# A change to a kernel

A Trainium2 kernel in raw Bass. Each change is traced through the code before it is run; then its result is given, and at the end why.

## The inputs

The reference program's inputs, by name, type and shape:

~~~text
x: float32 [2048, 256]
adj: int32 [2048, 2048]
L0_gnn_W: float32 [256, 256]
L1_gnn_W_nb: float32 [256, 256]
L1_gnn_b_nb: float32 [256]
L1_gnn_W_line: float32 [256, 256]
L1_gnn_b_line: float32 [256]
L2_gnn_W: float32 [256, 256]
L2_gnn_attn: float32 [512, 1]
L3_gnn_WQ: float32 [256, 256]
L3_gnn_WK: float32 [256, 256]
L3_gnn_WV: float32 [256, 256]
L3_gnn_we: float32 [1, 32]
L3_gnn_be: float32 [1]
~~~

## The kernel

This version passes the check below. Parts that the changes do not touch are left out, as marked.

~~~python
from contextlib import ExitStack
import numpy as np
import concourse.bass as bass
from concourse import mybir
ALU = mybir.AluOpType
ACT = mybir.ActivationFunctionType
F32 = mybir.dt.float32
F16 = mybir.dt.float16
BF16 = mybir.dt.bfloat16
F8 = mybir.dt.float8e4
U8 = mybir.dt.uint8
U16 = mybir.dt.uint16
I32 = mybir.dt.int32
U32 = mybir.dt.uint32
AX_X = mybir.AxisListType.X
ABSMAX = bass.bass_isa.ReduceOp.absmax
P = 128
N, D, H = 2048, 256, 8
DH = D // H
T = N // P
K = D // P
CH = 512
C = N // CH
TC = CH // P
NEIGHBORS = 64
EPS = 1e-5
L0_EPS = 1e-8
NEG = -(2.0 ** 120)
SCALING = float(DH) ** -0.5
H_UP = 2.0 ** 11
W_UP = 2.0 ** 13
G_DOWN = 2.0 ** -18
UNIT_UP = 2.0 ** 13
E_UP = 2.0 ** 14
UNIT_DOWN = 0.5 / UNIT_UP ** 2
ABOVE_ONE = 1.0 + 2.0 ** -23
TINY = 2.0 ** -40
LN2 = float(np.log(2.0))
W0, WNB, WLINE, W2, WQ, WK, WV, WS, WE = range(9)
A_M = 0
A_MT = A_M + T * N
A_SG, A_K4 = A_MT, A_MT + 2 * H * N
A_G = A_MT + 2 * T * N
A_R3 = A_G + T * 2 * (D + 2) * 2
A_UB = A_R3 + 2 * K * N * 2
A_XB = A_UB + 4 * N
A_F = A_XB + 4 * N
A_X = A_F + 24576
A_W = A_X + T * D * 4
A_D = A_W + 16384
A_END = A_D + 2048
def adjacency_net(nc, x, adj, weights, attn, b_nb, b_line, we, be, out, stop):
    with ExitStack() as ctx:
        def sb(name, shape, dt):
            return ctx.enter_context(nc.sbuf_tensor(name, shape, dt))
        def sem(name):
            return ctx.enter_context(nc.semaphore(name))
        arena = sb("arena", [P, A_END], U8)
        SIZE = {F32: 4, F16: 2, BF16: 2, F8: 1, U8: 1, U16: 2, I32: 4, U32: 4}
# ... lines 60 to 76 left out
        G = at(A_G, [T, 2, D + 2], F16)
# ... lines 78 to 85 left out
        hn = [at(A_F + 8192 + 4096 * b, [2, TC, D], F16) for b in range(2)]
        hT = [at(A_F + 16384 + 4096 * b, [2, K, CH], F16) for b in range(2)]
        ident = sb("ident", [P, P], BF16)
        ident16 = sb("ident16", [P, P], F16)
# ... lines 90 to 106 left out
        psum = ctx.enter_context(nc.psum_tensor("psum", [P, 8, CH], F32))
        def tp(b, dt=F16):
            return psum[:, 2 * b:2 * b + 2, :].rearrange("p a b -> p (a b)").bitcast(dt)
# ... lines 110 to 113 left out
        def stage_end(eng, k):
            eng.drain().then_inc(barrier_sem, 1)
            eng.wait_ge(barrier_sem, 5 * k)
# ... lines 117 to 129 left out
        def load_sync(sp):
            for i, w in enumerate(weights):
                sp.dma_start(wraw[:, i], w.rearrange("(k p) o -> p k o", p=P)).then_inc(w_ld, 16)
            a = attn.rearrange("(a d) o -> (o a) d", a=2)
# ... lines 134 to 163 left out
        def load_tensor(pe):
            pe.wait_ge(consts_ok, 3)
            pe.sem_inc(tp_ok, 2)
            with pe.Fori(0, T // 2) as i:
                for b in range(2):
                    pe.wait_ge(bb_ok, i * 2 + b + 3)
                    pe.wait_ge(mt_ok, i * 2 + b + 1)
                    for j in range(T):
                        last = pe.transpose(tp(b, BF16)[:, P * j:P * j + P], bb[b][:, P * j:P * j + P], ident[:])
                    last.then_inc(tp_ok, 1)
        def load_scalar(act):
            act.sem_inc(mt_ok, 2)
            with act.Fori(0, T // 2) as i:
                for b in range(2):
                    act.wait_ge(tp_ok, i * 2 + b + 3)
                    act.sem_inc(gate, 1)
                    act.activation(no_edge_T[:, :, bass.ds(i * 256 + b * P, P)],
                                   tp(b, BF16).rearrange("p (j i) -> p j i", j=T), ACT.Copy, scale=NEG
                                   ).then_inc(mt_ok, 1)
        def load_vector(dve):
            count = [0]
            def step(ins):
                count[0] += 1
                ins.then_inc(wp, 1)
                dve.wait_ge(wp, count[0])
# ... lines 189 to 243 left out
        class Front:
            def __init__(self, name):
                self.stats = sem(name + "_stats")
                self.h_ok = sem(name + "_h")
                self.split_ok = sem(name + "_split")
                self.turned = sem(name + "_turned")
                self.hT_ok = sem(name + "_hT")
                self.lin_ok = sem(name + "_linear")
                self.post_a = sem(name + "_post_act")
                self.post_v = sem(name + "_post_dve")
                self.a0, self.std_ok = sem(name + "_a"), sem(name + "_std")
# ... lines 255 to 269 left out
                def split(g):
                    dve.wait_ge(self.h_ok, TC * (g + 1))
                    if g >= 2:
                        dve.wait_ge(self.turned, g - 1)
                    dve.tensor_copy(hn[g % 2][:, 0], h32[g % 2]).then_inc(self.split_ok, 1)
                    dve.wait_ge(self.split_ok, 2 * g + 1)
                    dve.tensor_tensor(hn[g % 2][:, 1], h32[g % 2], hn[g % 2][:, 0], ALU.subtract
                                      ).then_inc(self.split_ok, 1)
# ... lines 278 to 284 left out
            def scalar(self, act):
# ... lines 286 to 288 left out
                def relu(g):
                    if g >= 2:
                        act.wait_ge(self.split_ok, 2 * (g - 1))
                    for t in range(TC):
                        i = TC * g + t
                        act.activation(h32[g % 2][:, t], xs[:, i], ACT.Relu, scale=r2[:, i:i + 1],
                                       bias=nbias[:, i:i + 1]).then_inc(self.h_ok, 1)
                def turn(g):
                    act.wait_ge(self.turned, g + 1)
                    if g >= 2:
                        act.wait_ge(self.lin_ok, g - 1)
                    act.activation(hT[g % 2].rearrange("p a b c -> p (a b c)"), tp(g % 2), ACT.Copy
                                   ).then_inc(self.hT_ok, 1)
                relu(0)
# ... lines 303 to 314 left out
                def turn(g):
                    pe.wait_ge(self.split_ok, 2 * g + 2)
                    if g >= 2:
                        pe.wait_ge(self.hT_ok, g - 1)
                    for hl in range(2):
                        for k in range(K):
                            for t in range(TC):
                                c = ((hl * K + k) * TC + t) * P
                                last = pe.transpose(tp(g % 2)[:, c:c + P], hn[g % 2][:, hl, t, P * k:P * k + P],
                                                    ident16[:])
                    last.then_inc(self.turned, 1)
                def lin(g):
                    pe.wait_ge(self.hT_ok, g + 1)
                    self.linear(pe, g).then_inc(self.lin_ok, 1)
# ... lines 329 to 336 left out
        TERMS = ((0, 0), (0, 1), (1, 0))
        def product(pe, dst, lhs, rhs):
            n = 0
            for a, b in TERMS:
                for k in range(K):
                    last = pe.matmul(dst, lhs(a, k), rhs(b, k), start=(n == 0), stop=(n == len(TERMS) * K - 1))
                    n += 1
            return last
        def lin_bank(t):
            return psum[:, 4 + t, :]
        def linear_rows(w, n, front):
            def linear(pe, g):
                if g >= 1:
                    pe.wait_ge(front().post_a, front().copies * g)
                    if front().adds_to_x:
                        pe.wait_ge(front().post_v, front().adds_to_x * g)
                for t in range(TC):
                    last = product(pe, lin_bank(t)[:, 0:n], lambda hl, k: hT[g % 2][:, hl, k, P * t:P * t + P],
                                   lambda hl, k: w[:, hl, k, 0:n])
                return last
            return linear
# ... lines 358 to 367 left out
        def l0_post_act(act, g):
            f = fronts[0]
            act.wait_ge(f.lin_ok, g + 1)
            act.activation(gf[:, TC * g:TC * g + TC], psum[:, 4:8, 0:D], ACT.Copy, scale=G_DOWN).then_inc(f.post_a, 1)
        def l0_post_dve(dve, g):
            f = fronts[0]
            dve.wait_ge(f.post_a, g + 1)
            i = TC * g
            dve.tensor_copy(G[:, i:i + TC, 0, 0:D], gf[:, i:i + TC]).then_inc(f.post_v, 1)
            dve.wait_ge(f.post_v, 2 * g + 1)
            dve.tensor_tensor(G[:, i:i + TC, 1, 0:D], gf[:, i:i + TC], G[:, i:i + TC, 0, 0:D], ALU.subtract
                              ).then_inc(f.post_v, 1)
        def l0_unit_vector(dve):
# ... lines 381 to 394 left out
            dve.wait_ge(l0n, T + 5)
            dve.tensor_scalar(bcol, acol, -0.5 * float(np.log(L0_EPS)), None, ALU.add).then_inc(l0n, 1)
            for g in range(C):
                b = g % 2
# ... lines 399 to 434 left out
        def l0_unit_scalar(act):
            act.wait_ge(l0n, T + 1)
            act.activation(std, veps, ACT.Sqrt).then_inc(l0n_a, 1)
            act.activation(bcol, veps, ACT.Ln).then_inc(l0n_a, 1)
            for g in range(C):
                act.wait_ge(l0b_t, g + 1)
                act.activation(WhnT[:, :, :, CH * g:CH * g + CH], tp(g % 2).rearrange("p (a b c) -> p a b c", a=2, b=K),
                               ACT.Copy).then_inc(l0b_a, 1)
            for g in range(C):
                act.wait_ge(l0u, g + 1)
                act.wait_ge(l0b_v, 6 * C)
                act.activation(u_b[:, CH * g:CH * g + CH], psum[:, 4 + g, :], ACT.Copy).then_inc(l0u_a, 1)
        den = [at(A_F + 2048 * b, [CH], F32) for b in range(2)]
        sim = [at(A_F + 4096 + 2048 * b, [CH], F32) for b in range(2)]
        num = [at(A_F + 8192 + 2048 * b, [CH], F32) for b in range(2)]
        num_hl = [at(A_F + 12288 + 2048 * b, [2, CH], F16) for b in range(3)]
        el_tmp = at(A_F + 18432, [D + 2], F32)
        el_tmp2 = at(A_F + 18432 + 1040, [D], F32)
        el_tmp3 = at(A_F + 18432 + 2064, [D], F32)
        class Attention:
            def __init__(self, name):
                self.scores = sem(name + "_scores")
                self.den = sem(name + "_den")
                self.rec = sem(name + "_rec")
                self.sim = sem(name + "_sim")
                self.num = sem(name + "_num")
                self.hi = sem(name + "_hi")
                self.lo = sem(name + "_lo")
                self.summed = sem(name + "_summed")
                self.taken = sem(name + "_taken")
                self.ep = sem(name + "_epilogue")
                self.ep_a = sem(name + "_elu")
        A0 = Attention("l0")
        S_BANK = (4, 5, 6)
        def av_step(pe, A, c, j):
            n = c * T + j
            pe.wait_ge(A.lo, n + 4)
            if j == 0:
                pe.wait_ge(A.taken, c + 1)
            e = num_hl[j % 3]
            for t in range(TC):
                o = psum[:, t, 0:D + 1]
                pe.matmul(o, e[:, 0, P * t:P * t + P], G[:, j, 0, 0:D + 1], start=(j == 0), stop=False)
                pe.matmul(o, e[:, 0, P * t:P * t + P], G[:, j, 1, 0:D + 1], start=False, stop=False)
                last = pe.matmul(o, e[:, 1, P * t:P * t + P], G[:, j, 0, 0:D + 1], start=False, stop=(j == T - 1))
            last.then_inc(A.summed, 1)
        def l0_tensor(pe):
            A = A0
            pe.sem_inc(A.scores, 3)
            pe.sem_inc(A.summed, 3)
            with pe.Fori(0, C) as c:
                def scores(j):
                    pe.wait_ge(A.sim, c * T + j + 1)
                    dst = psum[:, S_BANK[j % 3], :]
                    pe.matmul(dst, ident[:], no_edge_T[:, j, bass.ds(c * CH, CH)], start=True, stop=False)
                    m = 0
                    for a, b in TERMS:
                        for k in range(K):
                            m += 1
                            last = pe.matmul(dst, WhnT[:, a, k, P * j:P * j + P], WhnT[:, b, k, bass.ds(c * CH, CH)],
                                             start=False, stop=(m == 3 * K))
                    last.then_inc(A.scores, 1)
# ... lines 497 to 502 left out
        def l0_scalar(act):
            A = A0
# ... lines 505 to 507 left out
            with act.Fori(0, C) as c:
                def den_(j):
                    act.wait_ge(A.sim, c * T + j + 2)
                    act.sem_inc(gate, 1)
                    act.activation(den[j % 2], u_b[:, bass.ds(c * CH, CH)], ACT.Tanh, bias=bcol[:, j:j + 1]
                                   ).then_inc(A.den, 1)
                den_(0)
# ... lines 515 to 524 left out
        def l0_vector(dve):
            A = A0
# ... lines 527 to 531 left out
                def lo_(j):
                    n = c * T + j
                    dve.wait_ge(A.hi, n + 4)
                    dve.tensor_tensor(num_hl[j % 3][:, 1], num[j % 2], num_hl[j % 3][:, 0], ALU.subtract
                                      ).then_inc(A.lo, 1)
# ... lines 537 to 560 left out
        class Spread:
            def __init__(self, name):
                self.diag, self.out, self.kept = sem(name + "_diag"), sem(name + "_out"), sem(name + "_kept")
            def vector(self, dve, col):
                for g in range(C):
                    if g >= 1:
                        dve.wait_ge(self.out, g)
                    for t in range(TC):
                        i = TC * g + t
                        dve.tensor_scalar(diag[:, t], ident32[:], col(i), None, ALU.mult).then_inc(self.diag, 1)
            def tensor(self, pe):
                for g in range(C):
                    pe.wait_ge(self.diag, TC * (g + 1))
                    for t in range(TC):
                        last = pe.matmul(psum[:, 4 + g, P * t:P * t + P], ones32[:], diag[:, t], start=True,
                                         stop=True)
                    last.then_inc(self.out, 1)
            def scalar(self, act, dst):
                for g in range(C):
                    act.wait_ge(self.out, g + 1)
                    act.activation(dst[:, CH * g:CH * g + CH], psum[:, 4 + g, :], ACT.Copy).then_inc(self.kept, 1)
        diag = at(A_F + 16384, [TC, P], F32)
        gfb = [at(A_UB + 4096 * b, [TC, D], F32) for b in range(2)]
# ... lines 584 to 587 left out
        def l1_load(sp):
            sp.dma_start(b_rows[:, 0], b_nb.partition_broadcast(P)).then_inc(b_ld, 16)
            sp.dma_start(b_rows[:, 1], b_line.partition_broadcast(P)).then_inc(b_ld, 16)
        def split_post_act(i):
            def post(act, g):
                f = fronts[i]
                act.wait_ge(f.lin_ok, g + 1)
                if g >= 2:
                    act.wait_ge(f.post_v, f.per_v * (g - 1))
                act.activation(gfb[g % 2], psum[:, 4:8, 0:D], ACT.Copy, scale=G_DOWN).then_inc(f.post_a, 1)
                if i == 2:
                    act.activation(s12[:, TC * g:TC * g + TC, :], psum[:, 4:8, D:D + 2], ACT.Identity,
                                   scale=kL[:, WS:WS + 1]).then_inc(f.post_a, 1)
            return post
# ... lines 602 to 630 left out
        def l1_scalar(act):
            act.sem_inc(e_ok, 2)
            act.sem_inc(ktc_ok, 2)
            def edges(t, b, n):
                act.wait_ge(run_ok, n + 1)
                act.sem_inc(gate, 1)
                act.activation(edge[b], no_edge[:, bass.ds(t, 1), :].rearrange("p a j -> p (a j)"), ACT.Copy,
                               scale=-1.0, bias=1.0).then_inc(e_ok, 1)
            with act.Fori(0, T // 2) as i:
                for b in range(2):
                    edges(i * 2 + b, b, i * 2 + b)
                for b in range(2):
                    n = i * 2 + b
                    act.wait_ge(kt_ok, n + 3)
                    act.wait_ge(agg_ok, n + 1)
                    act.activation(keepT[b].rearrange("p j i -> p (j i)"), tp(b, BF16), ACT.Copy
                                   ).then_inc(ktc_ok, 1)
        def l1_vector(dve):
            dve.memset(cap, float(NEIGHBORS)).then_inc(l1_c, 1)
            for b in range(2):
                dve.memset(run[b][:, 0:1], 0.0).then_inc(l1_c, 1)
# ... lines 652 to 655 left out
                def count(b):
                    n = i * 2 + b
                    dve.wait_ge(e_ok, n + 3)
                    dve.wait_ge(keep_ok, n + 1)
                    dve.tensor_tensor_scan(run[b][:, 1:N + 1], edge[b], cap, 0.0, ALU.add, ALU.min
                                           ).then_inc(run_ok, 1)
                    dve.wait_ge(run_ok, n + 3)
# ... lines 663 to 686 left out
        def l1_pool(pool):
            pool.sem_inc(keep_ok, 2)
            with pool.Fori(0, T // 2) as i:
                for b in range(2):
                    n = i * 2 + b
                    pool.wait_ge(run_ok, n + 3)
                    pool.wait_ge(kt_ok, n + 1)
                    nc.gpsimd.tensor_tensor(keep[b], run[b][:, 1:N + 1], run[b][:, 0:N], ALU.subtract
                                            ).then_inc(keep_ok, 1)
        def l1_tensor(pe):
            pe.sem_inc(kt_ok, 2)
            pe.sem_inc(agg_ok, 2)
            with pe.Fori(0, T // 2) as i:
# ... lines 700 to 706 left out
                for b in range(2):
# ... lines 708 to 710 left out
                    for j in range(T):
                        for hl in range(2):
                            last = pe.matmul(psum[:, 4 + b, 0:D], keepT[b][:, j], G[:, j, hl, 0:D],
                                             start=(j == 0 and hl == 0), stop=(j == T - 1 and hl == 1))
                    last.then_inc(agg_ok, 1)
        s2_b = at(A_UB, [N], F32)
# ... lines 717 to 736 left out
            def step(ins):
                count[0] += 1
                ins.then_inc(l2p, 1)
                dve.wait_ge(l2p, count[0])
# ... lines 741 to 751 left out
        def l2_pre_tensor(pe):
            spread_s2.tensor(pe)
            pe.wait_ge(spread_s2.kept, C)
            for j in range(T):
                for hl in range(2):
                    last = pe.matmul(psum[:, 0, 0:D + 1], ones16[:], G[:, j, hl, 0:D + 1],
                                     start=(j == 0 and hl == 0), stop=(j == T - 1 and hl == 1))
            last.then_inc(cs_ok, 1)
            spread_a.tensor(pe)
            pe.wait_ge(spread_a.kept, C)
            spread_b.tensor(pe)
        def l2_pre_scalar(act):
            spread_s2.scalar(act, s2_b)
            for t in range(T):
                if t >= 2:
                    act.wait_ge(mx_ok, t - 1)
                act.activation(mneg[t % 2], no_edge[:, t], ACT.Copy, scale=NEG).then_inc(mneg_ok, 1)
            act.wait_ge(cs_ok, 1)
            act.activation(colsum[:, 0:D + 1], psum[:, 0, 0:D + 1], ACT.Copy).then_inc(csk_ok, 1)
            spread_a.scalar(act, a_b)
            spread_b.scalar(act, b_b)
        A2 = Attention("l2")
        def l2_tensor(pe):
            pe.sem_inc(A2.summed, 3)
            with pe.Fori(0, C) as c:
                for j in range(T):
                    av_step(pe, A2, c, j)
        def l2_scalar(act):
            A = A2
            for s in (A.den, A.num, A.hi):
                act.sem_inc(s, 3)
            with act.Fori(0, C) as c:
                def fifth(j):
                    act.wait_ge(A.rec, c * T + j + 2)
                    act.sem_inc(gate, 1)
                    act.activation(den[j % 2], b_b[:, bass.ds(c * CH, CH)], ACT.Identity, bias=s2fifth[:, j:j + 1]
                                   ).then_inc(A.den, 1)
                fifth(0)
                fifth(1)
                for j in range(T):
                    n = c * T + j
                    act.wait_ge(A.sim, n + 4)
                    act.wait_ge(A.lo, n + 2)
                    act.activation(num[j % 2], sim[j % 2], ACT.Exp).then_inc(A.num, 1)
                    act.wait_ge(A.num, n + 4)
                    act.wait_ge(A.summed, n + 1)
                    act.activation(num_hl[j % 3][:, 0], num[j % 2], ACT.Copy, scale=E_UP).then_inc(A.hi, 1)
                    if j + 2 < T:
                        fifth(j + 2)
                for t in range(TC):
                    act.wait_ge(A.ep, c * 7 * TC + t * 7 + 7)
                    act.activation(el_tmp3, el_tmp2, ACT.Exp).then_inc(A.ep_a, 1)
        def l2_vector(dve):
            A = A2
            for s in (A.rec, A.sim, A.lo):
                dve.sem_inc(s, 3)
            dve.sem_inc(A.taken, 1)
            dve.sem_inc(A.ep, 2)
            with dve.Fori(0, C) as c:
                def lo_(j):
                    n = c * T + j
                    dve.wait_ge(A.hi, n + 4)
                    dve.scalar_tensor_tensor(num_hl[j % 3][:, 1], num[j % 2], E_UP, num_hl[j % 3][:, 0], ALU.mult,
                                             ALU.subtract).then_inc(A.lo, 1)
                for j in range(T):
                    n = c * T + j
                    dve.wait_ge(A.den, n + 4)
                    dve.wait_ge(A.num, n + 2)
                    dve.scalar_tensor_tensor(sim[j % 2], a_b[:, bass.ds(c * CH, CH)], s12[:, j, 1:2], den[j % 2],
                                             ALU.add, ALU.max).then_inc(A.rec, 1)
                    dve.wait_ge(A.rec, n + 4)
                    dve.tensor_tensor(sim[j % 2], sim[j % 2],
                                      no_edge_T[:, j, bass.ds(c * CH, CH)], ALU.add
                                      ).then_inc(A.sim, 1)
                    if j >= 1:
                        lo_(j - 1)
                lo_(T - 1)
                dve.wait_ge(A.summed, c * T + T + 3)
                for t in range(TC):
                    o = psum[:, t, 0:D + 1]
                    k0 = c * 7 * TC + t * 7 + 2
                    i = c * TC + t
                    dve.wait_ge(A.ep, k0)
                    dve.scalar_tensor_tensor(el_tmp[:, 0:D + 1], colsum[:, 0:D + 1], empty[:, bass.ds(i, 1)], o,
                                             ALU.mult, ALU.add).then_inc(A.ep, 1)
                    dve.wait_ge(A.ep, k0 + 1)
                    dve.reciprocal(tiny[:, 0:1], el_tmp[:, D:D + 1]).then_inc(A.ep, 1)
                    dve.wait_ge(A.ep, k0 + 2)
                    dve.tensor_scalar(tiny[:, 1:2], tiny[:, 0:1], kG[:, W2:W2 + 1], None, ALU.mult).then_inc(A.ep, 1)
                    dve.wait_ge(A.ep, k0 + 3)
                    dve.tensor_scalar(el_tmp[:, 0:D], el_tmp[:, 0:D], tiny[:, 1:2], None, ALU.mult
                                      ).then_inc(A.ep, 1)
                    dve.wait_ge(A.ep, k0 + 4)
                    dve.tensor_scalar(el_tmp2, el_tmp[:, 0:D], 0.0, None, ALU.min).then_inc(A.ep, 1)
                    dve.wait_ge(A.ep, k0 + 5)
                    dve.scalar_tensor_tensor(el_tmp[:, 0:D], el_tmp[:, 0:D], 0.0, xs[:, bass.ds(i, 1), :].rearrange(
                        "p a d -> p (a d)"), ALU.max, ALU.add).then_inc(A.ep, 1)
                    dve.wait_ge(A.ep, k0 + 6)
                    dve.wait_ge(A.ep_a, i + 1)
                    dve.scalar_tensor_tensor(xs[:, bass.ds(i, 1), :].rearrange("p a d -> p (a d)"), el_tmp3, -1.0,
                                             el_tmp[:, 0:D], ALU.add, ALU.add).then_inc(A.ep, 1)
                dve.wait_ge(A.ep, c * 7 * TC + 7 * TC + 2)
                dve.sem_inc(A.taken, 1)
        q_c = at(A_SG, [K, 2, N], F16)
        k_c = at(A_SG + 16384, [K, 2, N], F16)
        q4 = at(A_R3, [H, N], F16)
        k4 = at(A_K4, [H, N], F16)
        q_lin = sem("f3_qk_linear")
        vf = zline
        def l3_linear(pe, g):
            f = fronts[3]
            if g >= 1:
                pe.wait_ge(f.post_a, 3 * g)
            for w, bank in ((wsq, 4), (wsk, 6)):
                for d in range(K):
                    last = product(pe, psum[:, bank + d, :], lambda hl, k: w[:, hl, k, P * d:P * d + P],
                                   lambda hl, k: hT[g % 2][:, hl, k])
            last.then_inc(q_lin, 1)
            pe.wait_ge(f.post_a, 3 * g + 1)
            for t in range(TC):
                last = product(pe, psum[:, 4 + t // 2, D * (t % 2):D * (t % 2) + D],
                               lambda hl, k: hT[g % 2][:, hl, k, P * t:P * t + P], lambda hl, k: wsv[:, hl, k])
            return last
        def l3_post_act(act, g):
            f = fronts[3]
            act.wait_ge(q_lin, g + 1)
            if g >= 1:
                act.wait_ge(f.post_v, 6 * g)
            act.activation(gfb[0].rearrange("p t d -> p (t d)"), psum[:, 4:6, :].rearrange("p a b -> p (a b)"),
                           ACT.Copy, scale=-G_DOWN).then_inc(f.post_a, 1)
            act.activation(gfb[1].rearrange("p t d -> p (t d)"), psum[:, 6:8, :].rearrange("p a b -> p (a b)"),
                           ACT.Identity, scale=sc[:, 5:6], bias=wec[:, 0:1]).then_inc(f.post_a, 1)
            act.wait_ge(f.lin_ok, g + 1)
            act.activation(vf.rearrange("p t d -> p (t d)"), psum[:, 4:6, :].rearrange("p a b -> p (a b)"),
                           ACT.Copy, scale=G_DOWN).then_inc(f.post_a, 1)
        def l3_post_dve(dve, g):
            f = fronts[3]
            r = TC * g
            for i, (src, dst) in enumerate((
                    (gfb[0].rearrange("p t d -> p (t d)").rearrange("p (a b) -> p a b", a=K),
                     lambda hl: q_c[:, :, hl, CH * g:CH * g + CH]),
                    (gfb[1].rearrange("p t d -> p (t d)").rearrange("p (a b) -> p a b", a=K),
                     lambda hl: k_c[:, :, hl, CH * g:CH * g + CH]),
                    (vf, lambda hl: G[:, r:r + TC, hl, 0:D]))):
                dve.wait_ge(f.post_a, 3 * g + i + 1)
                dve.tensor_copy(dst(0), src).then_inc(f.post_v, 1)
                dve.wait_ge(f.post_v, 6 * g + 2 * i + 1)
                dve.tensor_tensor(dst(1), src, dst(0), ALU.subtract).then_inc(f.post_v, 1)
        x_save = nc.dram_tensor("x_save", (N, D), F32, kind="Internal").ap().rearrange("(t p) d -> p t d", p=P)
        lay_ld, lay_late, xs_ld = sem("l3_rows_laid"), sem("l3_rows_laid_late"), sem("l3_x_saved")
        qk_dram = nc.dram_tensor("qk_rows", (2, K, 2, P, N), F16, kind="Internal").ap()
        qk_saved = sem("l3_qk_saved")
        def rows_of_heads(eng, dst, which, k, r, hl, cols, done):
            eng.dma_start(dst[DH * r:DH * r + DH, 4 * k:4 * k + 4, cols],
                          qk_dram[which, k, hl, :, cols].rearrange("(h p) c -> p h c", p=DH)).then_inc(done, 16)
        def l3_lay_sync(sp):
            for g in range(C):
                cols = slice(CH * g, CH * g + CH)
                for i, c in ((1, k_c), (0, q_c)):
                    sp.wait_ge(fronts[3].post_v, 6 * g + (2, 4)[i])
                    for k in range(K):
                        sp.dma_start(qk_dram[i, k, :, :, cols].rearrange("l p c -> p l c"), c[:, k, :, cols]
                                     ).then_inc(qk_saved, 16)
                sp.wait_ge(qk_saved, 16 * 4 * (g + 1))
                for r in range(4):
                    rows_of_heads(sp, q4, 0, 0, r, r // 2, cols, lay_ld)
                    for k in range(K):
                        rows_of_heads(sp, k4, 1, k, r, r % 2, cols, lay_ld)
                if g == 0:
                    sp.dma_start(x_save, xs).then_inc(xs_ld, 16)
            sp.wait_ge(xs_ld, 16)
            sp.wait_ge(lay_ld, 16 * 12 * C)
        HB = 2 * CH
        SLOTS = [(0, 0)] + [s for h in range(1, H) for s in ((h, 0), (h - 1, 1))] + [(H - 1, 1)]
        FIRST, SECOND = ({h: SLOTS.index((h, q)) for h in range(H)} for q in range(2))
        m3 = [at(A_F + 8192 * b, [N], F32) for b in range(2)]
        hb = [at(A_F + 16384 + 4096 * b, [T, P], U16) for b in range(2)]
        bits = at(A_W, [N], U16)
        x_in = [at(A_W + 4096 + 1024 * b, [D], F32) for b in range(2)]
        res = [at(A_W + 6144 + 1024 * b, [D], F32) for b in range(2)]
        o_hi = at(A_W + 8192, [D], F32)
        ms = [at(o, [N], F32) for o in (A_X, A_X + 8192, A_W + 9216)]
        picks = [at(A_SG + 16384 * b, [H, N], F8) for b in range(2)]
        names = ("scores", "row_min", "picks", "packed", "bits", "unpacked", "values", "out_hi", "out",
                 "mask")
        sc_ok, tt_ok, sg_ok, pk_ok, pe_ok, up_ok, av_ok, oa_ok, od_ok, m3_ok = (
            sem("l3_" + n) for n in names)
        xt_ld, st_ok = [sem("l3_x0"), sem("l3_x1")], [sem("l3_stored0"), sem("l3_stored1")]
        gate_v, gate_t = sem("dve_gate"), sem("pe_gate")
        row_min = sb("row_min", [P, 2, H], F32)
        PS_OFF, MS_OFF = (0, 1), (0, 2)
        def ms_of(par, h):
            return (h + MS_OFF[par]) % 3
        def need(eng, s, v):
            if not isinstance(v, int) or v > 0:
                eng.wait_ge(s, v)
        def steps(eng, step):
            step(0, 0, 0)
            step(1, 0, 1)
            with eng.Fori(1, T // 2 - 1) as i:
                step(i * 2, i, 0)
                step(i * 2 + 1, i, 1)
            step(T - 2, T // 2 - 1, 0)
            step(T - 1, T // 2 - 1, 1)
            step(T, T // 2, 0)
            step(T + 1, T // 2, 1)
        def has(n, delay):
            return not isinstance(n, int) or 0 <= n - delay < T
        def l3_tensor(pe):
            def step(n, k, par):
                def scores(s):
                    h, q = SLOTS[s]
                    buf = (s + PS_OFF[par]) % 3
                    if isinstance(n, int) and n == 0 and q == 0 and h == H // 2:
                        pe.wait_ge(lay_late, 16 * 4)
                    if s >= 3:
                        need(pe, tt_ok, n * 16 + s - 2)
                    else:
                        old = max(o for o in range(13, 16) if (o + PS_OFF[1 - par]) % 3 == buf)
                        need(pe, tt_ok, n * 16 + old - 15)
                    for c in range(2):
                        last = pe.matmul(psum[:, 2 * buf + c, :], q4[:, h, bass.ds(n * P, P)],
                                         k4[:, h, HB * q + CH * c:HB * q + CH * c + CH], start=True, stop=True)
                    last.then_inc(sc_ok, 1)
                def pack(g):
                    need(pe, sg_ok, n * 8)
                    need(pe, pe_ok, n * 4 - 4 + g)
                    pe.sem_inc(gate_t, 1)
                    for kb in range(4):
                        for h in range(H):
                            j = 4 * g + kb
                            last = pe.matmul(psum[:, 6, P * kb:P * kb + P], picks[1 - par][:, h, P * j:P * j + P],
                                             head_bit[:, h], start=(h == 0), stop=(h == H - 1))
                    last.then_inc(pk_ok, 1)
                def values(d, h):
                    need(pe, up_ok, n * 8 - 8 * d + h + 1)
                    if h == 0:
                        need(pe, od_ok, n * 2 - 2 * d + 4)
                    for j in range(T):
                        last = pe.matmul(psum[:, 7, 64 * h:64 * h + 64], hb[h % 2][:, j].bitcast(F16),
                                         G[:, j, :, DH * h:DH * h + DH], start=(j == 0), stop=(j == T - 1))
                    last.then_inc(av_ok, 1)
                late = {s: h for s, h in zip(PE_VALUES_LATE, range(4, H))}
                early = {s: h for s, h in zip(PE_VALUES, range(4))}
                packs = {s: g for g, s in enumerate(PE_PACK)}
                for s in range(16):
                    if has(n, 0):
                        scores(s)
                    if s in late and has(n, 2):
                        values(2, late[s])
                    if s in packs and has(n, 1):
                        pack(packs[s])
                    if s in early and has(n, 1):
                        values(1, early[s])
            pe.wait_ge(lay_ld, 16 * 12 * C)
            steps(pe, step)
        PE_VALUES_LATE, PE_PACK, PE_VALUES = (0, 1, 2, 3), (4, 6, 8, 9), (12, 13, 14, 15)
        DVE_UNPACK, DVE_TAKE, ACT_MASK = (10, 11, 12, 13, 14, 15), 5, 6
        def l3_vector(dve):
            def step(n, k, par):
                def scan(s):
                    h, q = SLOTS[s]
                    buf = (s + PS_OFF[par]) % 3
                    need(dve, sc_ok, n * 16 + s + 1)
                    if q == 0:
                        if h >= 3:
                            need(dve, sg_ok, n * 8 + h - 2)
                        else:
                            old = max(o for o in range(5, 8) if ms_of(1 - par, o) == ms_of(par, h))
                            need(dve, sg_ok, n * 8 + old - 7)
                    else:
                        need(dve, tt_ok, n * 16 + FIRST[h] + 1)
                    if s == 0:
                        need(dve, m3_ok, n + 1)
                    dve.sem_inc(gate_v, 1)
                    part = slice(HB * q, HB * q + HB)
                    dve.tensor_tensor_reduce(ms[ms_of(par, h)][:, part],
                                             psum[:, 2 * buf:2 * buf + 2, :].rearrange("p a b -> p (a b)"),
                                             m3[par][:, part], 1.0, -0.5 * NEG if q == 0 else row_min[:, 0, h:h + 1],
                                             ALU.add, ALU.min, row_min[:, q, h:h + 1]).then_inc(tt_ok, 1)
                def unpack(d, h):
                    need(dve, pe_ok, n * 4 + 4 - 4 * d)
                    need(dve, av_ok, n * 8 - 8 * d + h - 1)
                    dve.tensor_scalar(hb[h % 2].rearrange("p j i -> p (j i)"), bits, 14 - h, 0x4000,
                                      ALU.logical_shift_left, ALU.bitwise_and).then_inc(up_ok, 1)
                def take():
                    need(dve, oa_ok, n - 1)
                    lo = psum[:, 7, :].rearrange("p (h a d) -> p h a d", h=H, a=2)[:, :, 1, :]
                    dve.scalar_tensor_tensor(o_hi.rearrange("p (h d) -> p h d", h=H), lo, sc[:, 6:7],
                                             o_hi.rearrange("p (h d) -> p h d", h=H), ALU.mult, ALU.add
                                             ).then_inc(od_ok, 1)
                def add_x():
                    need(dve, od_ok, n * 2 - 4 + 5)
                    need(dve, xt_ld[par], k * 16)
                    need(dve, st_ok[par], k * 16)
                    dve.tensor_tensor(res[par], o_hi, x_in[par], ALU.add).then_inc(od_ok, 1)
                if has(n, 2):
                    unpack(2, 6)
                    unpack(2, 7)
                for s in range(16):
                    if has(n, 0):
                        scan(s)
                    if s == DVE_TAKE and has(n, 2):
                        take()
                    if s == DVE_TAKE + 1 and has(n, 2):
                        add_x()
                    if s in DVE_UNPACK and has(n, 1):
                        unpack(1, DVE_UNPACK.index(s))
            dve.tensor_scalar(sc[:, 6:7], kG[:, WV:WV + 1], 1.0 / 16, None, ALU.mult).then_inc(l3c, 1)
            dve.tensor_scalar(sc[:, 7:8], bec[:], -1.0, None, ALU.mult).then_inc(l3c, 1)
            dve.wait_ge(l3c, 2)
            dve.sem_inc(od_ok, 4)
            steps(dve, step)
        l3c = sem("l3_const")
        def l3_scalar(act):
            def step(n, k, par):
                def sign(h):
                    need(act, tt_ok, n * 16 + SECOND[h] + 1)
                    if h == 0:
                        need(act, pk_ok, n * 4 - 4)
                    act.sem_inc(gate, 1)
                    act.activation(picks[par][:, h], ms[ms_of(par, h)], ACT.Sign, bias=row_min[:, 1, h:h + 1],
                                   scale=-1.0, saturate=False).then_inc(sg_ok, 1)
                def to_bits(g):
                    need(act, pk_ok, n * 4 - 4 + g + 1)
                    need(act, up_ok, n * 8 - 8)
                    act.activation(bits[:, CH * g:CH * g + CH], psum[:, 6, :], ACT.Copy, bias=float(2 ** H - 1)
                                   ).then_inc(pe_ok, 1)
                def mask(m):
                    if m > 1 or not isinstance(m, int):
                        act.wait_ge(tt_ok, m * 16 - 16)
                    act.sem_inc(gate, 1)
                    act.activation(m3[m % 2 if isinstance(m, int) else 1 - par],
                                   no_edge[:, bass.ds(m, 1), :].rearrange("p a j -> p (a j)"), ACT.Identity,
                                   scale=-NEG, bias=sc[:, 7:8]).then_inc(m3_ok, 1)
                if isinstance(n, int) and n == 0:
                    mask(0)
                for h in range(H):
                    if has(n, 0):
                        sign(h)
                    if h == ACT_MASK and has(n, -1):
                        mask(n + 1)
                    if h == 1 and has(n, 2):
                        need(act, av_ok, n * 8 - 8)
                        need(act, od_ok, n * 2 - 4 + 4)
                        hi = psum[:, 7, :].rearrange("p (h a d) -> p h a d", h=H, a=2)[:, :, 0, :]
                        act.activation(o_hi.rearrange("p (h d) -> p h d", h=H), hi, ACT.Identity, scale=sc[:, 6:7]
                                       ).then_inc(oa_ok, 1)
                    if 1 <= h <= 4 and has(n, 1):
                        to_bits(h - 1)
            act.wait_ge(l3c, 2)
            steps(act, step)
        def l3_sync(sp):
            for r in range(4):
                rows_of_heads(sp, q4, 0, 1, r, r // 2, slice(0, N), lay_late)
            sp.wait_ge(lay_late, 16 * 4)
            for s in st_ok:
                sp.sem_inc(s, 16)
            with sp.Fori(0, T // 2) as i:
                for par in range(2):
                    n = i * 2 + par
                    sp.wait_ge(od_ok, n * 2 + 2)
                    sp.dma_start(x_in[par], x_save[:, bass.ds(n, 1), :]).then_inc(xt_ld[par], 16)
                    sp.wait_ge(od_ok, n * 2 + 6)
                    sp.dma_start(out_t[:, bass.ds(n, 1), :], res[par]).then_inc(st_ok[par], 16)
            for s in st_ok:
                sp.wait_ge(s, 16 + 16 * (T // 2))
        fronts = {}
        def new_front(i, name, copies, adds_to_x, w, n, pa, pv, linear=None):
            f = Front(name)
            f.copies, f.adds_to_x = copies, adds_to_x
            f.post_act, f.post_dve = pa, pv
            f.linear = linear or linear_rows(w, n, lambda: fronts[i])
            fronts[i] = f
        new_front(0, "f0", 1, 0, ws0, D, l0_post_act, l0_post_dve)
        new_front(1, "f1", 1, 8, ws1, 2 * D, split_post_act(1), split_post_dve(1))
        new_front(2, "f2", 2, 0, ws2, D + 2, split_post_act(2), split_post_dve(2))
        new_front(3, "f3", 3, 0, None, 0, l3_post_act, l3_post_dve, l3_linear)
        fronts[1].per_v, fronts[2].per_v = 8, 2
        block = ctx.enter_context(nc.Block())
        def finish_sync(sp):
            sp.dma_start(out_t, xs).then_inc(x_ld, 16)
            sp.wait_ge(x_ld, 32)
        def restore_vector(dve):
            dve.wait_ge(dg, 2 * T + 1)
            with dve.Fori(0, T) as i:
                dve.tensor_scalar(no_edge_T_flat[:, bass.ds(i * (N + P), P)], diag_save[:, bass.ds(i, 1), :], NEG, None,
                                  ALU.mult).then_inc(dg, 1)
        def front_stage(i):
            return dict(vector=fronts[i].vector, scalar=fronts[i].scalar, tensor=fronts[i].tensor)
        stages = [
            dict(sync=load_sync, pool=load_pool, vector=load_vector, scalar=load_scalar, tensor=load_tensor),
            front_stage(0),
            dict(vector=l0_unit_vector, scalar=l0_unit_scalar, tensor=l0_unit_tensor),
            dict(vector=l0_vector, scalar=l0_scalar, tensor=l0_tensor),
            dict(sync=l1_load, vector=lambda e: (restore_vector(e), fronts[1].vector(e)), scalar=fronts[1].scalar,
                 tensor=fronts[1].tensor),
            dict(pool=l1_pool, vector=l1_vector, scalar=l1_scalar, tensor=l1_tensor),
            front_stage(2),
            dict(vector=l2_pre_vector, scalar=l2_pre_scalar, tensor=l2_pre_tensor),
            dict(vector=l2_vector, scalar=l2_scalar, tensor=l2_tensor),
            dict(sync=l3_lay_sync, **front_stage(3)),
            dict(sync=l3_sync, vector=l3_vector, scalar=l3_scalar, tensor=l3_tensor),
        ]
        if stop:
            stages = stages[:stop]
        def run_stages(eng, name):
            for k, s in enumerate(stages):
                if name in s:
                    s[name](eng)
                stage_end(eng, k + 1)
        @block.sync
        def _(sp):
            run_stages(sp, "sync")
            if stop:
                finish_sync(sp)
        @block.gpsimd
        def _(pool):
            run_stages(pool, "pool")
        @block.vector
        def _(dve):
            run_stages(dve, "vector")
        @block.scalar
        def _(act):
            run_stages(act, "scalar")
        @block.tensor
        def _(pe):
            run_stages(pe, "tensor")
def kernel(**inputs):
    import numpy as np
    import concourse.bacc as bacc
    from concourse.bass_utils import run_bass_kernel_spmd
    nc = bacc.Bacc("TRN2", target_bir_lowering=False, num_devices=1)
    arrays = {}
    def given(name, array):
        arrays[name] = np.ascontiguousarray(array)
        return nc.dram_tensor(name, array.shape, mybir.dt.from_np(array.dtype), kind="ExternalInput").ap()
    g = {k: np.asarray(v) for k, v in inputs.items()}
    x, adj = given("x", g["x"]), given("adj", g["adj"])
    weights = [given("w0_T", g["L0_gnn_W"].T), given("w_nb_T", g["L1_gnn_W_nb"].T),
               given("w_line_T", g["L1_gnn_W_line"].T), given("w2", g["L2_gnn_W"]),
               given("wq_T", g["L3_gnn_WQ"].T), given("wk_T", g["L3_gnn_WK"].T), given("wv_T", g["L3_gnn_WV"].T)]
    attn, b_nb, b_line = given("attn", g["L2_gnn_attn"]), given("b_nb", g["L1_gnn_b_nb"]), given("b_line", g["L1_gnn_b_line"])
    we, be = given("we", g["L3_gnn_we"]), given("be", g["L3_gnn_be"])
    out = nc.dram_tensor("out", (N, D), F32, kind="ExternalOutput").ap()
    adjacency_net(nc, x, adj, weights, attn, b_nb, b_line, we, be, out, 0)
    r = run_bass_kernel_spmd(nc, [arrays], core_ids=[0])
    return r.results[0]["out"]
~~~

## The check

Each version is built for the chip and then run in the instruction-level simulator with its race detector on. The run must end, and the outputs must be finite and agree with the reference within bounds. A version can fail by a data race, a semaphore race, a deadlock, NaN or inf, wrong values, a read of memory that it has not written, or a refusal by the build. The simulator fills memory that was never written with NaN and refuses most reads of bytes that still belong to an earlier tile.

## Change 1, to the kernel above

~~~diff
--- before.py
+++ after.py
@@ -975,12 +975,13 @@
                     last.then_inc(sc_ok, 1)
                 def pack(g):
                     need(pe, sg_ok, n * 8)
-                    need(pe, pe_ok, n * 4 - 4 + g)
+                    need(pe, pe_ok, n * 8 - 8 + g - 1)
                     pe.sem_inc(gate_t, 1)
-                    for kb in range(4):
+                    for kb in range(2):
                         for h in range(H):
-                            j = 4 * g + kb
-                            last = pe.matmul(psum[:, 6, P * kb:P * kb + P], picks[1 - par][:, h, P * j:P * j + P],
+                            j = 2 * g + kb
+                            c = P * (j % 4)
+                            last = pe.matmul(psum[:, 6, c:c + P], picks[1 - par][:, h, P * j:P * j + P],
                                              head_bit[:, h], start=(h == 0), stop=(h == H - 1))
                     last.then_inc(pk_ok, 1)
                 def values(d, h):
@@ -991,22 +992,22 @@
                         last = pe.matmul(psum[:, 7, 64 * h:64 * h + 64], hb[h % 2][:, j].bitcast(F16),
                                          G[:, j, :, DH * h:DH * h + DH], start=(j == 0), stop=(j == T - 1))
                     last.then_inc(av_ok, 1)
-                late = {s: h for s, h in zip(PE_VALUES_LATE, range(4, H))}
-                early = {s: h for s, h in zip(PE_VALUES, range(4))}
-                packs = {s: g for g, s in enumerate(PE_PACK)}
                 for s in range(16):
                     if has(n, 0):
                         scores(s)
-                    if s in late and has(n, 2):
-                        values(2, late[s])
-                    if s in packs and has(n, 1):
-                        pack(packs[s])
-                    if s in early and has(n, 1):
-                        values(1, early[s])
+                    for h in range(H):
+                        if PE_VALUES[h] == 16 + s and has(n, 2):
+                            values(2, h)
+                    for g in range(8):
+                        if PE_PACK[g] == s and has(n, 1):
+                            pack(g)
+                    for h in range(H):
+                        if PE_VALUES[h] == s and has(n, 1):
+                            values(1, h)
             pe.wait_ge(lay_ld, 16 * 12 * C)
             steps(pe, step)
-        PE_VALUES_LATE, PE_PACK, PE_VALUES = (0, 1, 2, 3), (4, 6, 8, 9), (12, 13, 14, 15)
-        DVE_UNPACK, DVE_TAKE, ACT_MASK = (10, 11, 12, 13, 14, 15), 5, 6
+        PE_PACK, PE_VALUES = (4, 4, 6, 7, 8, 9, 10, 11), (14, 15, 16, 17, 18, 18, 19, 20)
+        DVE_UNPACK, DVE_TAKE, ACT_MASK = (11, 12, 13, 14, 15, 15, 16, 17), 6, 5
         def l3_vector(dve):
             def step(n, k, par):
                 def scan(s):
@@ -1030,7 +1031,7 @@
                                              m3[par][:, part], 1.0, -0.5 * NEG if q == 0 else row_min[:, 0, h:h + 1],
                                              ALU.add, ALU.min, row_min[:, q, h:h + 1]).then_inc(tt_ok, 1)
                 def unpack(d, h):
-                    need(dve, pe_ok, n * 4 + 4 - 4 * d)
+                    need(dve, pe_ok, n * 8 + 8 - 8 * d)
                     need(dve, av_ok, n * 8 - 8 * d + h - 1)
                     dve.tensor_scalar(hb[h % 2].rearrange("p j i -> p (j i)"), bits, 14 - h, 0x4000,
                                       ALU.logical_shift_left, ALU.bitwise_and).then_inc(up_ok, 1)
@@ -1045,9 +1046,6 @@
                     need(dve, xt_ld[par], k * 16)
                     need(dve, st_ok[par], k * 16)
                     dve.tensor_tensor(res[par], o_hi, x_in[par], ALU.add).then_inc(od_ok, 1)
-                if has(n, 2):
-                    unpack(2, 6)
-                    unpack(2, 7)
                 for s in range(16):
                     if has(n, 0):
                         scan(s)
@@ -1055,8 +1053,11 @@
                         take()
                     if s == DVE_TAKE + 1 and has(n, 2):
                         add_x()
-                    if s in DVE_UNPACK and has(n, 1):
-                        unpack(1, DVE_UNPACK.index(s))
+                    for h in range(H):
+                        if DVE_UNPACK[h] == 16 + s and has(n, 2):
+                            unpack(2, h)
+                        if DVE_UNPACK[h] == s and has(n, 1):
+                            unpack(1, h)
             dve.tensor_scalar(sc[:, 6:7], kG[:, WV:WV + 1], 1.0 / 16, None, ALU.mult).then_inc(l3c, 1)
             dve.tensor_scalar(sc[:, 7:8], bec[:], -1.0, None, ALU.mult).then_inc(l3c, 1)
             dve.wait_ge(l3c, 2)
@@ -1068,14 +1069,15 @@
                 def sign(h):
                     need(act, tt_ok, n * 16 + SECOND[h] + 1)
                     if h == 0:
-                        need(act, pk_ok, n * 4 - 4)
+                        need(act, pk_ok, n * 8 - 8)
                     act.sem_inc(gate, 1)
                     act.activation(picks[par][:, h], ms[ms_of(par, h)], ACT.Sign, bias=row_min[:, 1, h:h + 1],
                                    scale=-1.0, saturate=False).then_inc(sg_ok, 1)
                 def to_bits(g):
-                    need(act, pk_ok, n * 4 - 4 + g + 1)
+                    need(act, pk_ok, n * 8 - 8 + g + 1)
                     need(act, up_ok, n * 8 - 8)
-                    act.activation(bits[:, CH * g:CH * g + CH], psum[:, 6, :], ACT.Copy, bias=float(2 ** H - 1)
+                    c = 2 * P * (g % 2)
+                    act.activation(bits[:, 2 * P * g:2 * P * g + 2 * P], psum[:, 6, c:c + 2 * P], ACT.Copy, bias=float(2 ** H - 1)
                                    ).then_inc(pe_ok, 1)
                 def mask(m):
                     if m > 1 or not isinstance(m, int):
@@ -1097,8 +1099,9 @@
                         hi = psum[:, 7, :].rearrange("p (h a d) -> p h a d", h=H, a=2)[:, :, 0, :]
                         act.activation(o_hi.rearrange("p (h d) -> p h d", h=H), hi, ACT.Identity, scale=sc[:, 6:7]
                                        ).then_inc(oa_ok, 1)
-                    if 1 <= h <= 4 and has(n, 1):
-                        to_bits(h - 1)
+                    if h < 4 and has(n, 1):
+                        to_bits(2 * h)
+                        to_bits(2 * h + 1)
             act.wait_ge(l3c, 2)
             steps(act, step)
         def l3_sync(sp):
~~~

### Trace

1. Hunks in order.
- `pack`: wait on `pe_ok` becomes `n*8-8+g-1`. Eight groups of two key blocks, `j=2g+kb`, written to PSUM bank 6 at column `P*(j%4)`. Even g uses columns 0..255, odd g uses 256..511.
- PE schedule: `PE_PACK=(4,4,6,7,8,9,10,11)`, `PE_VALUES=(14,15,16,17,18,18,19,20)`. Entries of 16 or more run in the next step with d=2.
- Constants: `DVE_UNPACK=(11,12,13,14,15,15,16,17)`, `DVE_TAKE=6`, `ACT_MASK=5`.
- `unpack`: wait on `pe_ok` becomes `n*8+8-8d`.
- The leading `unpack(2,6)` and `unpack(2,7)` are removed and reappear after slots 0 and 1.
- `sign(0)`: wait on `pk_ok` becomes `n*8-8`.
- `to_bits`: wait on `pk_ok` becomes `n*8-8+g+1`. It reads 256 columns of bank 6 at `2P*(g%2)` and writes `bits[:, 256g:256g+256]`.
- ACT calls `to_bits(2h)` and `to_bits(2h+1)` for h<4.

2. Counts. `pk_ok` and `pe_ok` now rise by 8 per row tile. Step n packs tile n-1, so both stand at 8(n-1) before it.
- `to_bits(g)` needs 8(n-1)+g+1, which means pack g of this step is complete.
- `unpack(1,h)` needs 8n: all eight `to_bits` of step n. `unpack(2,h)` needs 8n-8: all eight of step n-1.
- `sign(0)` needs 8n-8: the packs of step n-1, which read `picks[par]`.
- `up_ok` order per tile is h=0..5 in step n, then 6 and 7 in step n+1. `av_ok` order is h=0,1 in step n, then 2..7. Both ascend, so the unchanged count formulas hold.
- Indices: j runs 0..15 and `bits` columns run 0..2047, within [N]. Group g covers keys 256g..256g+255, matching its `bits` slice.

3. Does the schedule deadlock? Step n=1 by hand, with local counts.
- DVE s=11 holds `unpack(1,0)`, which needs `pe_ok` 8, so `to_bits(7)`, so `pack(7)`.
- `pack(7)` sits after `scores(11)`, which needs `tt_ok` 16+9, scan 8. It also needs `pe_ok` 6, so `to_bits(5)`.
- SLOTS gives SECOND = (2,4,6,8,10,12,14,15) and FIRST = (0,1,3,5,7,9,11,13).
- ACT order: sign0, tb0, tb1, sign1, tb2, tb3, sign2, tb4, tb5, sign3, tb6, tb7. sign3 needs scan 8, which precedes DVE s=11.
- tb1 needs `pack(1)` at PE s=4. `scores(4)` needs scan 1 and `sg_ok` 8 is from step 0: met.
- scan(5) is h=3, q=0, and needs `sg_ok` n*8+1, sign0: no pack dependence.
- scan(7) is h=4 and needs sign1, behind tb1: met. scan(9) needs sign2, behind tb3, so `pack(3)` at PE s=7. `scores(7)` needs scan 4: met.
- scan(11) needs sign3, behind tb5, so `pack(5)` at s=9, after `scores(9)` (scan 6): met.
- `pack(6)` at s=10 needs tb4 and `pack(7)` needs tb5, both ahead of sign3.
No cycle in step 1.

4. Middle step, n=2, with the d=2 work added.
- PE: `values(2,2)` s=0, (2,3) s=1, (2,4) and (2,5) s=2, (2,6) s=3, (2,7) s=4, ahead of `pack(0)`.
- `unpack(1,h)` in the earlier step needs `av_ok` local h-1, that is values h-2 complete. `unpack(1,2)` at DVE s=13 needs `values(1,0)` at PE s=14, after `scores(14)`, which needs scan 11. `values(1,0)` needs `unpack(1,0)`: met.
- `unpack(1,3)` at s=14 needs `values(1,1)` at PE s=15, after `scores(15)` (scan 12): met.
- `unpack(1,4)` at s=15 needs `values(2,2)` of the next step, after `scores(0)` of that step. For next n=2, par=0: buf=0, old is the o in 13..15 with (o+1)%3==0, so 14. The wait is `tt_ok` 32-1=31, scan 14 of the previous step: met.
- `unpack(1,5)` needs `values(2,3)`, after the next `scores(1)`. For par=0: buf=1, o=15, wait 32, scan 15, issued before the s=15 unpacks. For par=1: buf=2, o=14. Both met.
- `unpack(2,6)` after scan(0) needs values 4 at PE s=2. `scores(2)` waits only on old scans, and values 4 needs unpack 4: met.
- `unpack(2,7)` needs values 5, also at s=2. `values(2,6)` follows `scores(3)`, which needs scan 0. `values(2,7)` follows `scores(4)`, which needs scan 1. All met.
- tb0 needs `up_ok` 8n-8, `unpack(2,7)` at DVE s=1, independent of ACT's later work.
- The `hi` copy at h=1 needs all values, done by PE s=4. `take` at DVE s=6 needs `oa_ok`, behind sign1 (scan 4): met.
- `mask(n+1)` at h=5 waits on `tt_ok` 16n, the previous step's scans: met.
The tail steps n=16 and 17 drop scores and scans and keep the same order. No deadlock is found.

5. Bank 6 sharing. The old wait `n*4-4+g` made pack g wait for `to_bits(g-1)`, so PE and ACT alternated on the bank. The new wait is 8(n-1)+g-1, so pack g waits only for `to_bits(g-2)`. First use, n=1:
- `pack(0)` has value -1 and `pack(1)` has value 0. `need` skips both.
- `pack(0)` writes bank 6 columns 0..255, then increments `pk_ok` to 1.
- `to_bits(0)` needs `pk_ok` 1 and `up_ok` 0 (skipped). It reads columns 0..255 of bank 6, all 128 partitions.
- `pack(1)` follows at once at s=4 and writes columns 256..511 of bank 6, all 128 partitions.
Question: does anything order `pack(1)` against `to_bits(0)`? ACT waits only for `pk_ok` 1, after sign0, which waits on scan 2 and on nothing from `pack(1)`. PE waits on `sg_ok` 8, from step 0, and its `gate_t` increment is no wait. Neither instruction waits on the other.

6. Are disjoint columns enough? The Trainium skill, "PSUM — Partial Sum Buffer", states that two engines on one bank and quadrant at once collide whether they touch the same bytes or disjoint columns. The reader mostly gets wrong data, and guarding must be by bank and quadrant, not by address. Both accesses cover all four quadrants. The pattern recurs: `pack(2)` needs `pe_ok` 1 only, so it is unordered with `to_bits(1)`, and so on to `pack(7)` against `to_bits(6)`. For n≥2, `pack(0)` needs 8(n-1)-1, leaving the previous `to_bits(7)` outside that wait. There `values(2,7)` precedes it and chains through `unpack`'s wait on `pe_ok` 8n-8, which closes that pair alone.

7. Byte-level reuse. pack g overwrites the half read by `to_bits(g-2)`, which is exactly what `pe_ok` g-1 covers. `start=(h==0)` clears the bank's written bits but not its data. Each 128-column group finishes its eight matmuls before the next start, so the sums are right.

8. Other buffers. `hb[h%2]` is rewritten by unpack h after `av_ok` shows values h-2 done. `bits` is rewritten after `up_ok` 8n-8, all unpacks of the earlier tile. Bank 7: `values(1,0)` waits on `od_ok` 2n+2, while `take` of this step brings it to 2n+1 and `add_x` to 2n+2, given the start of 4. The reads of bank 7 are therefore finished. No new space is allocated.

9. Weighing. Counts, indices and the schedule close, and no deadlock appears. The fault left is the unordered pair on PSUM bank 6: PE writing one half while ACT reads the other, first in step n=1 between `pack(1)` and `to_bits(0)`. The missing order holds on every schedule. A pass would require the detector to track PSUM by bytes only. The forecast is a data race in the form of a PSUM bank conflict.

Verdict before the run: it fails with a data race (chance of passing: 22 in 100).

### Result

The version failed with a data race.

~~~text
PsumBankConflict: PSUM bank conflict (core 0): Activation READ(psum) and the earlier PE WRITE(psum) both use PSUM bank 6, partitions 0-31, and nothing orders them: the earlier instruction is PE instruction #3978 and engine Activation is only synchronized with PE instructions through #3962.
Prior Instruction I-5986 :  PE Matmult out=[dt.float32@psum_set+3456:[[4096, 128], [1, 128]]] in=[dt.bfloat16@head_bit_set+896:[[1024, 128], [1, 128]], dt.float8e4@arena_set+47488:[[206976, 128], [1, 128]]] start_tensor_calc=False stop_tensor_calc=True tile_size=(128, 128) tile_position=(0, 0)  update:S[l3_packed]++1
Current Instruction I-3551 : ACT Activation wait:S[l3_packed]>=1 out=[dt.uint16@arena_set+94272:[[103488, 128], [1, 256]]] in=[dt.float32@psum_set+3072:[[4096, 128], [1, 256]], 255, 1, 0] func=ActivationFunctionType.Copy  update:S[l3_bits]++1
~~~

## Trying a fix

Steps 5 and 6 found this fault. The message's PE write at psum+3456 is `pack(1)`'s last matmul, bank 6 columns 384 to 511; the Activation at psum+3072, waiting for `l3_packed` 1, is `to_bits(0)`. The `- 1` in `pack`'s `pe_ok` wait dropped their order.

~~~diff
--- before.py
+++ after.py
@@ -976,5 +976,5 @@
                 def pack(g):
                     need(pe, sg_ok, n * 8)
-                    need(pe, pe_ok, n * 8 - 8 + g - 1)
+                    need(pe, pe_ok, n * 8 - 8 + g)
                     pe.sem_inc(gate_t, 1)
                     for kb in range(2):
~~~

Each `pack(g)` now follows `to_bits(g-1)`, and each `to_bits(g)` already waits for `pack(g)`, so bank 6 alternates. The risk is a cycle: `pack(1)` needs `to_bits(0)`, behind scan 2; `pack(3)`, `pack(5)` and `pack(7)` need scans 4, 6 and 8, whose scores PE issued earlier. `to_bits(0)` also needs `unpack(2,7)`, fed by values at slot 2. No cycle appears, and the other counts are unchanged. Chance of passing: 91 in 100.

The patched version passed the check.

The pass confirms that the bank 6 pairs are now ordered and that the eight packs and the moved slots run to the end; the patched version was not run on a chip. The patch cures the fault: `pack(g)` follows `to_bits(g-1)`. It gives up filling one half of the bank while ACT reads the other, but keeps the two-block groups and the new schedule.

## Why change 1 failed

The rule that decides is the one in the Trainium skill, "PSUM — Partial Sum Buffer": two engines on one bank and quadrant collide even at disjoint columns. Before the change, `n * 4 - 4 + g` made pack g wait for `to_bits(g-1)`, so PE and ACT took turns on the bank.

On a chip, an overlap would raise `PSUM_COLLISION` and likely corrupt the read (not run).

The trace in hindsight. Steps 5 and 6 decided it, by naming the pair and applying the bank and quadrant rule. No step rested on left-out lines. The result settles the doubt in step 9: the detector tracks PSUM by bank and partitions, not by bytes alone. The failing run stopped at the conflict, so it did not test the deadlock finding of steps 3 and 4. The patched version ran to the end with eight packs, the same slots and a stricter wait in `pack`, which bears that finding out.

To carry over. When a change splits one PSUM bank into column halves so that PE fills one half while ACT or DVE reads the other, check that a wait, direct or through a chain, orders each PE write to that bank and quadrant against each access of it by the other engine, in one direction or the other, and not only against accesses of the same columns.
